# A change to a kernel

A Trainium2 kernel in raw Bass. Each change is traced through the code before it is run; then its result is given, and at the end why.

## The inputs

From the reference program:

~~~python
kernel_name = 'mk_dlrm_tower_d1_rec_r8_782db6'
~~~

The reference program's inputs, by name, type and shape:

~~~text
dense_ctx: float32 [2048, 16]
ids: int32 [2048, 32]
tbl_0: float32 [125000, 64]
tbl_1: float32 [1000, 64]
tbl_2: float32 [1000, 64]
tbl_3: float32 [1250, 64]
tbl_4: float32 [12500, 64]
tbl_5: float32 [1000, 64]
tbl_6: float32 [1250, 64]
tbl_7: float32 [12500, 64]
tbl_8: float32 [1250, 64]
tbl_9: float32 [1000, 64]
tbl_10: float32 [12500, 64]
tbl_11: float32 [1250, 64]
tbl_12: float32 [125000, 64]
tbl_13: float32 [125000, 64]
tbl_14: float32 [12500, 64]
tbl_15: float32 [12500, 64]
tbl_16: float32 [1000, 64]
tbl_17: float32 [12500, 64]
tbl_18: float32 [1000, 64]
tbl_19: float32 [1250, 64]
tbl_20: float32 [1000, 64]
tbl_21: float32 [12500, 64]
tbl_22: float32 [12500, 64]
tbl_23: float32 [1250, 64]
tbl_24: float32 [1000, 64]
tbl_25: float32 [1250, 64]
tbl_26: float32 [1000, 64]
tbl_27: float32 [1000, 64]
tbl_28: float32 [1000, 64]
tbl_29: float32 [1250, 64]
tbl_30: float32 [1000, 64]
tbl_31: float32 [1250, 64]
W_top1: float32 [544, 512]
b_top1: float32 [512]
W_top2: float32 [512, 256]
b_top2: float32 [256]
W_top3: float32 [256, 1]
L0_rec_kernels: float32 [496, 64, 64]
~~~

## The kernel

This version passes the check below.

~~~python
from contextlib import ExitStack
import concourse.bass as bass
from concourse import mybir
B, F, D = 2048, 32, 64
DENSE, H1, H2 = 16, 512, 256
P = 128
NQ = 4
QB = B // NQ
TILES = QB // P
STAGES = F // 2
GATHERS = 2 * TILES
GR = 4
PR = 7
MR = 3
def pair_index(i, j):
    return i * F - i * (i + 1) // 2 + j - i - 1
DOUBLES = []
FIRST = []
for _a in range(STAGES):
    FIRST.append(len(DOUBLES))
    DOUBLES += [(_a, _a, _m, _m) for _m in range(_a)]
    if _a % 2:
        DOUBLES.append((_a - 1, _a, _a - 1, _a))
ND = len(DOUBLES)
GROUP = 4
NG = ND // GROUP
QUADS = ND // 2
BATCH = [[("u", 2 * g), ("u", 2 * g + 1)] for g in range(NG)]
for _s, _g in enumerate((19, 22, 27, 29)):
    BATCH[_g].append(("s", _s))
BLOCK_ENDS = [1, 9, 17, 24, 31]
BLOCK_OF = [sum(g > e for e in BLOCK_ENDS) for g in range(NG)]
NB = len(BLOCK_ENDS)
ROW = {}
for _b in range(NB):
    _all = [x for g in range(NG) if BLOCK_OF[g] == _b for x in BATCH[g]]
    assert len(_all) <= 16
    for _n, _x in enumerate(_all):
        ROW[_x] = (_b, _n, len(_all))
DENSE_ROW = 16
SUMS_UPTO = [sum(1 for h in range(g + 1) for k, _ in BATCH[h] if k == "s") for g in range(NG)]
K_LOADS = [4, 4, 8] + [16] * 7
K_OF = [n for n, size in enumerate(K_LOADS) for _ in range(size)]
BEFORE, AFTER = {}, {}
def group_of_stage(q, a):
    return 14 + 32 * (q - 1) + 2 * a
for _a in range(STAGES):
    _g = 0 if _a < 3 else min(FIRST[_a] // GROUP - (_a > 5), (4 * _a - 7) // 3)
    BEFORE.setdefault((0, _g), []).append(("x", 0, _a))
for _q in range(1, NQ):
    for _n in range(H1 // P):
        AFTER.setdefault((_q, 1 + 2 * _n), []).append(("h1", _q - 1, _n))
    for _n in range(H2 // P):
        AFTER.setdefault((_q, 9 + 2 * _n), []).append(("h2", _q - 1, _n))
    AFTER.setdefault((_q, 13), []).append(("y", _q - 1, 0))
    for _a in range(STAGES):
        AFTER.setdefault(divmod(group_of_stage(_q, _a), NG), []).append(("x", _q, _a))
ORDER = [e for q in range(NQ) for g in range(NG) for e in BEFORE.get((q, g), []) + AFTER.get((q, g), [])]
PLACE = {e: n for n, e in enumerate(ORDER)}
def z_slot(q, b):
    return NB if b == 0 and q % 2 else b
def dlrm_tower(nc, ids, tables, kmat, dense_t, w1, b1, w2, b2, w3, out):
    fp32, i32 = mybir.dt.float32, mybir.dt.int32
    ALU = mybir.AluOpType
    ACT = mybir.ActivationFunctionType
    ctx = ExitStack()
    with ctx:
        def sb(name, shape, dt=fp32):
            return ctx.enter_context(nc.sbuf_tensor(name, shape, dt))
        def pb(name, shape, dt=fp32):
            return ctx.enter_context(nc.psum_tensor(name, shape, dt))
        def sem(name):
            return ctx.enter_context(nc.semaphore(name))
        k_sb = sb("k_sb", [P, ND, P])
        x_t = sb("x_t", [P, 2, STAGES, QB])
        gathered = sb("gathered", [P, GR, TILES, 2, D])
        prod = sb("prod", [P, PR, 2, QB])
        z_sb = sb("z_sb", [P, NB + 1, QB])
        w1_sb = sb("w1_sb", [P, NB, H1])
        w2_sb = sb("w2_sb", [P, H1 // P, H2])
        h1_sb = sb("h1_sb", [P, H1 // P, QB])
        h2_sb = sb("h2_sb", [P, H2 // P, QB])
        y_sb = sb("y_sb", [1, QB])
        idx = sb("idx", [P, NQ * F * TILES], i32)
        ident = sb("ident", [P, P])
        sel = sb("sel", [P, 62])
        b1_sb = sb("b1_sb", [P, H1 // P])
        b2_sb = sb("b2_sb", [P, H2 // P])
        w3_sb = sb("w3_sb", [P, H2 // P])
        m_ps = pb("m_ps", [P, MR, 2, QB])
        acc = pb("acc", [P, QB])
        tr = pb("tr", [P, QB])
        zeroed = sem("zeroed")
        consts_ready = sem("consts_ready")
        sel_zeroed = sem("sel_zeroed")
        idx_loaded = sem("idx_loaded")
        k_loaded = [sem(f"k_loaded{n}") for n in range(len(K_LOADS))]
        small_loaded = sem("small_loaded")
        weights_loaded = sem("weights_loaded")
        dense_loaded = sem("dense_loaded")
        stage_gathered = [sem(f"stage_gathered{r}") for r in range(GR)]
        tr_filled = sem("tr_filled")
        tr_kept = sem("tr_kept")
        unit_done = sem("unit_done")
        prod_ready = sem("prod_ready")
        reduced = sem("reduced")
        summed = sem("summed")
        z_kept = sem("z_kept")
        h1_summed = sem("h1_summed")
        h1_ready = sem("h1_ready")
        h2_summed = sem("h2_summed")
        h2_ready = sem("h2_ready")
        y_summed = sem("y_summed")
        y_ready = sem("y_ready")
        y_stored = sem("y_stored")
        LAST = NQ - 1
        def place(what, q, n):
            return PLACE[what, q, n] + 1
        block = ctx.enter_context(nc.Block())
        @block.gpsimd
        def _(pool):
            nc.gpsimd.memset(ident[:], 0.0).then_inc(zeroed, 1)
            pool.wait_ge(zeroed, 1)
            nc.gpsimd.affine_select(out=ident[:], in_=ident[:], compare_op=ALU.not_equal, fill=1.0,
                                    base=0, pattern=[[-1, P]], channel_multiplier=1).then_inc(consts_ready, 1)
            pool.wait_ge(idx_loaded, 16)
            for G in range(NQ * STAGES):
                q, a = divmod(G, STAGES)
                if G >= GR:
                    pool.wait_ge(tr_filled, place("x", *divmod(G - GR, STAGES)))
                for n in range(GATHERS):
                    t, f = divmod(n, 2)
                    if q:
                        pool.wait_ge(prod_ready, GROUP * (group_of_stage(q, a) - 3) + n)
                    col = ((q * STAGES + a) * 2 + f) * TILES + t
                    nc.gpsimd.indirect_dma_start(
                        out=gathered[:, G % GR, t, f, :], out_offset=None, in_=tables[2 * (STAGES - 1 - a) + f],
                        in_offset=bass.IndirectOffsetOnAxis(ap=idx[:, col:col + 1], axis=0),
                    ).then_inc(stage_gathered[G % GR], 16)
        @block.sync
        def _(sp):
            sp.dma_start(idx[:], ids).then_inc(idx_loaded, 16)
            at = 0
            for n, size in enumerate(K_LOADS):
                sp.dma_start(k_sb[:, at:at + size, :], kmat[:, at * P:(at + size) * P].rearrange("p (d n) -> p d n", n=P)).then_inc(k_loaded[n], 16)
                at += size
            sp.dma_start(b1_sb[:], b1).then_inc(small_loaded, 16)
            sp.dma_start(b2_sb[:], b2).then_inc(small_loaded, 16)
            sp.dma_start(w3_sb[:], w3).then_inc(small_loaded, 16)
            sp.dma_start(w1_sb[:], w1.rearrange("(k p) n -> p k n", p=P)).then_inc(weights_loaded, 16)
            sp.dma_start(w2_sb[:], w2.rearrange("(k p) n -> p k n", p=P)).then_inc(weights_loaded, 16)
            for q in range(NQ):
                sp.wait_ge(z_kept, q * NB + 1)
                sp.dma_start(z_sb[DENSE_ROW:DENSE_ROW + DENSE, z_slot(q, 0), :],
                             dense_t[:, q * QB:(q + 1) * QB]).then_inc(dense_loaded, 16)
                if q:
                    sp.wait_ge(tr_kept, place("y", q - 1, 0))
                    sp.dma_start(out[:, (q - 1) * QB:q * QB], y_sb[:]).then_inc(y_stored, 16)
            sp.wait_ge(y_ready, 1)
            sp.dma_start(out[:, LAST * QB:NQ * QB], y_sb[:]).then_inc(y_stored, 16)
            sp.wait_ge(y_stored, 16 * NQ)
        @block.scalar
        def _(act):
            def keep_x(q, a):
                act.wait_ge(tr_filled, place("x", q, a))
                if q >= 2 and a == 0:
                    act.wait_ge(prod_ready, (q - 1) * ND)
                    act.wait_ge(reduced, (q - 1) * QUADS)
                    act.wait_ge(summed, (q - 1) * 4)
                nc.scalar.activation(x_t[:, q % 2, a, :], tr[:], ACT.Copy).then_inc(tr_kept, 1)
            def keep_h1(q, n):
                act.wait_ge(tr_filled, place("h1", q, n))
                nc.scalar.activation(h1_sb[:, n, :], tr[:], ACT.Relu, bias=b1_sb[:, n:n + 1]).then_inc(tr_kept, 1)
            def keep_h2(q, n):
                act.wait_ge(tr_filled, place("h2", q, n))
                nc.scalar.activation(h2_sb[:, n, :], tr[:], ACT.Relu, bias=b2_sb[:, n:n + 1]).then_inc(tr_kept, 1)
            def keep_y(q):
                act.wait_ge(tr_filled, place("y", q, 0))
                if q:
                    act.wait_ge(y_stored, 16 * q)
                nc.scalar.activation(y_sb[:], tr[0:1, :], ACT.Copy).then_inc(tr_kept, 1)
            def keep(what, q, n):
                if what == "x":
                    keep_x(q, n)
                elif what == "h1":
                    keep_h1(q, n)
                elif what == "h2":
                    keep_h2(q, n)
                else:
                    keep_y(q)
            def keep_z(q, g):
                b = BLOCK_OF[g]
                act.wait_ge(reduced, q * QUADS + 2 * (g + 1))
                if SUMS_UPTO[g]:
                    act.wait_ge(summed, q * 4 + SUMS_UPTO[g])
                nc.scalar.activation(z_sb[:, z_slot(q, b), :], acc[:], ACT.Copy).then_inc(z_kept, 1)
            act.wait_ge(small_loaded, 48)
            for q in range(NQ):
                for g in range(NG):
                    for what in BEFORE.get((q, g), ()):
                        keep(*what)
                    if g - 1 in BLOCK_ENDS:
                        keep_z(q, g - 1)
                    if g == 0 and q:
                        keep_z(q - 1, NG - 1)
                    for what in AFTER.get((q, g), ()):
                        keep(*what)
            keep_z(LAST, NG - 1)
            for n in range(H1 // P):
                act.wait_ge(h1_summed, n + 1)
                nc.scalar.activation(h1_sb[:, n, :], m_ps[:, n // 2, n % 2, :], ACT.Relu,
                                     bias=b1_sb[:, n:n + 1]).then_inc(h1_ready, 1)
            for n in range(H2 // P):
                act.wait_ge(h2_summed, n + 1)
                nc.scalar.activation(h2_sb[:, n, :], m_ps[:, 2, n, :], ACT.Relu,
                                     bias=b2_sb[:, n:n + 1]).then_inc(h2_ready, 1)
            act.wait_ge(y_summed, 1)
            act.wait_ge(y_stored, 16 * LAST)
            nc.scalar.activation(y_sb[:], tr[0:1, :], ACT.Copy).then_inc(y_ready, 1)
        @block.vector
        def _(dve):
            nc.vector.memset(sel[:], 0.0).then_inc(sel_zeroed, 1)
            dve.wait_ge(sel_zeroed, 1)
            nc.vector.memset(sel[0:D, 30:31], 1.0).then_inc(consts_ready, 1)
            nc.vector.memset(sel[D:P, 31:32], 1.0).then_inc(consts_ready, 1)
            for q in range(NQ):
                for d in range(ND):
                    p, (_, _, u0, u1) = q * ND + d, DOUBLES[d]
                    dve.wait_ge(unit_done, p + 1)
                    if p >= PR:
                        dve.wait_ge(reduced, (p - PR) // 2 + 1)
                    if u0 == u1:
                        other = x_t[:, q % 2, u0, :].unsqueeze(1).to_broadcast([P, 2, QB])
                    else:
                        other = x_t[:, q % 2, u0:u1 + 1, :]
                    nc.vector.tensor_tensor(prod[:, p % PR, :, :], m_ps[:, p % MR, :, :], other, ALU.mult).then_inc(prod_ready, 1)
        @block.tensor
        def _(pe):
            pe.wait_ge(consts_ready, 3)
            def free_tr(what, q, n):
                if PLACE[what, q, n]:
                    pe.wait_ge(tr_kept, PLACE[what, q, n])
            def transpose(q, a):
                G = q * STAGES + a
                pe.wait_ge(stage_gathered[G % GR], (G // GR + 1) * GATHERS * 16)
                free_tr("x", q, a)
                for t in range(TILES):
                    last = nc.tensor.transpose(tr[:, t * P:(t + 1) * P],
                                               gathered[:, G % GR, t, :, :].rearrange("p f d -> p (f d)"), ident[:])
                last.then_inc(tr_filled, 1)
            def layer1(q, n, to, done):
                for b in range(NB):
                    last = nc.tensor.matmul(to, w1_sb[:, b, n * P:(n + 1) * P], z_sb[:, z_slot(q, b), :],
                                            start=(b == 0), stop=(b == NB - 1))
                last.then_inc(done, 1)
            def layer2(n, to, done):
                for c in range(H1 // P):
                    last = nc.tensor.matmul(to, w2_sb[:, c, n * P:(n + 1) * P], h1_sb[:, c, :],
                                            start=(c == 0), stop=(c == H1 // P - 1))
                last.then_inc(done, 1)
            def layer3(to, done):
                for c in range(H2 // P):
                    last = nc.tensor.matmul(to, w3_sb[:, c:c + 1], h2_sb[:, c, :],
                                            start=(c == 0), stop=(c == H2 // P - 1))
                last.then_inc(done, 1)
            def fill(what, q, n):
                if what == "x":
                    transpose(q, n)
                    return
                free_tr(what, q, n)
                if what == "h1":
                    if n == 0:
                        pe.wait_ge(weights_loaded, 32)
                        pe.wait_ge(z_kept, (q + 1) * NB)
                        pe.wait_ge(dense_loaded, 16 * (q + 1))
                    layer1(q, n, tr[:], tr_filled)
                elif what == "h2":
                    pe.wait_ge(tr_kept, place("h1", q, H1 // P - 1))
                    layer2(n, tr[:], tr_filled)
                else:
                    pe.wait_ge(tr_kept, place("h2", q, H2 // P - 1))
                    layer3(tr[0:1, :], tr_filled)
            def multiply(q, d):
                p, (a0, a1, _, _) = q * ND + d, DOUBLES[d]
                if q == 0:
                    pe.wait_ge(k_loaded[K_OF[d]], 16)
                if d == 0 or a1 != DOUBLES[d - 1][1]:
                    pe.wait_ge(tr_kept, place("x", q, a1))
                if p >= MR:
                    pe.wait_ge(prod_ready, p - MR + 1)
                nc.tensor.matmul(m_ps[:, p % MR, 0, :], k_sb[0:D, d, :], x_t[0:D, q % 2, a0, :], start=True, stop=True)
                nc.tensor.matmul(m_ps[:, p % MR, 1, :], k_sb[D:P, d, :], x_t[D:P, q % 2, a1, :],
                                 start=True, stop=True).then_inc(unit_done, 1)
            def reduce(q, g):
                if g == 0 or g - 1 in BLOCK_ENDS:
                    done = q * NB + BLOCK_OF[g]
                    if done:
                        pe.wait_ge(z_kept, done)
                for kind, n in BATCH[g]:
                    b, row, rows = ROW[kind, n]
                    if kind == "u":
                        pe.wait_ge(prod_ready, q * ND + 2 * n + 2)
                    else:
                        pe.wait_ge(tr_kept, place("x", q, 4 * n + 3))
                    for c in range(4):
                        data = prod[:, (q * ND + 2 * n + c // 2) % PR, c % 2, :] if kind == "u" else x_t[:, q % 2, 4 * n + c, :]
                        last = nc.tensor.matmul(acc[c * 32:c * 32 + 32, :], sel[:, 30 - 2 * row:62 - 2 * row], data,
                                                start=(row == 0), stop=(row == rows - 1))
                    last.then_inc(reduced if kind == "u" else summed, 1)
            for q in range(NQ):
                for g in range(NG):
                    for what in BEFORE.get((q, g), ()):
                        fill(*what)
                    for d in range(GROUP * g, GROUP * (g + 1)):
                        multiply(q, d)
                    if g:
                        reduce(q, g - 1)
                    elif q:
                        reduce(q - 1, NG - 1)
                    for what in AFTER.get((q, g), ()):
                        fill(*what)
            reduce(LAST, NG - 1)
            pe.wait_ge(dense_loaded, 16 * NQ)
            pe.wait_ge(z_kept, NQ * NB)
            for n in range(H1 // P):
                layer1(LAST, n, m_ps[:, n // 2, n % 2, :], h1_summed)
            pe.wait_ge(h1_ready, H1 // P)
            for n in range(H2 // P):
                layer2(n, m_ps[:, 2, n, :], h2_summed)
            pe.wait_ge(h2_ready, H2 // P)
            pe.wait_ge(tr_kept, len(ORDER))
            layer3(tr[0:1, :], y_summed)
def kernel(**inputs):
    import numpy as np
    import concourse.bacc as bacc
    from concourse.bass_utils import run_bass_kernel_spmd
    ids = np.asarray(inputs["ids"])
    k_in = np.asarray(inputs["L0_rec_kernels"])
    w1_in = np.asarray(inputs["W_top1"])
    ids_l = ids.reshape(NQ, TILES, P, STAGES, 2)[:, :, :, ::-1, :].transpose(2, 0, 3, 4, 1)
    k_l = np.zeros((P, ND, P), k_in.dtype)
    w1_l = np.zeros((NB, P, H1), w1_in.dtype)
    for d, (a0, a1, u0, u1) in enumerate(DOUBLES):
        b, row, _ = ROW["u", d // 2]
        for half, (a, u) in enumerate(((a0, u0), (a1, u1))):
            i = 2 * (STAGES - 1 - a) + half
            for t in range(2):
                j = 2 * (STAGES - 1 - u) + t
                if i == j or (u0 != u1 and t == half):
                    continue
                p = pair_index(min(i, j), max(i, j))
                k_l[half * D:half * D + D, d, t * D:t * D + D] = k_in[p] if i < j else k_in[p].T
                w1_l[b, 32 * ((d % 2) * 2 + half) + 2 * row + t] = w1_in[F + p]
    for a in range(STAGES):
        b, row, _ = ROW["s", a // 4]
        for t in range(2):
            w1_l[b, 32 * (a % 4) + 2 * row + t] = w1_in[2 * (STAGES - 1 - a) + t]
    w1_l[0, DENSE_ROW:DENSE_ROW + DENSE] = w1_in[w1_in.shape[0] - DENSE:]
    arrays = {
        "ids": np.ascontiguousarray(ids_l).reshape(P, NQ * F * TILES),
        "kmat": k_l.reshape(P, ND * P),
        "dense_t": np.ascontiguousarray(np.asarray(inputs["dense_ctx"]).T),
        "w1": w1_l.reshape(NB * P, H1),
        "b1": np.ascontiguousarray(np.asarray(inputs["b_top1"]).reshape(H1 // P, P).T),
        "w2": np.ascontiguousarray(inputs["W_top2"]),
        "b2": np.ascontiguousarray(np.asarray(inputs["b_top2"]).reshape(H2 // P, P).T),
        "w3": np.ascontiguousarray(np.asarray(inputs["W_top3"]).reshape(H2 // P, P).T),
    }
    for f in range(F):
        arrays[f"tbl_{f}"] = np.ascontiguousarray(inputs[f"tbl_{f}"])
    nc = bacc.Bacc("TRN2", target_bir_lowering=False, num_devices=1)
    aps = {name: nc.dram_tensor(f"in_{name}", a.shape, mybir.dt.from_np(a.dtype), kind="ExternalInput").ap()
           for name, a in arrays.items()}
    out = nc.dram_tensor("out_y", (1, B), mybir.dt.float32, kind="ExternalOutput").ap()
    dlrm_tower(nc, aps["ids"], [aps[f"tbl_{f}"] for f in range(F)], aps["kmat"], aps["dense_t"],
               aps["w1"], aps["b1"], aps["w2"], aps["b2"], aps["w3"], out)
    r = run_bass_kernel_spmd(nc, [{f"in_{n}": a for n, a in arrays.items()}], core_ids=[0])
    return np.asarray(r.results[0]["out_y"]).reshape(B, 1)
~~~

## The check

Each version is built for the chip and then run in the instruction-level simulator with its race detector on. The run must end, and the outputs must be finite and agree with the reference within bounds. A version can fail by a data race, a semaphore race, a deadlock, NaN or inf, wrong values, a read of memory that it has not written, or a refusal by the build. The simulator fills memory that was never written with NaN and refuses most reads of bytes that still belong to an earlier tile.

## Change 1, to the kernel above

~~~diff
--- before.py
+++ after.py
@@ -10,6 +10,7 @@
 STAGES = F // 2
 GATHERS = 2 * TILES
 GR = 4
+IN_FLIGHT = 4
 PR = 7
 MR = 3
 def pair_index(i, j):
@@ -132,6 +133,10 @@
                     t, f = divmod(n, 2)
                     if q:
                         pool.wait_ge(prod_ready, GROUP * (group_of_stage(q, a) - 3) + n)
+                    before = G * GATHERS + n - IN_FLIGHT
+                    if before >= 0:
+                        ring, back = before // GATHERS % GR, before // GATHERS // GR
+                        pool.wait_ge(stage_gathered[ring], (back * GATHERS + before % GATHERS + 1) * 16)
                     col = ((q * STAGES + a) * 2 + f) * TILES + t
                     nc.gpsimd.indirect_dma_start(
                         out=gathered[:, G % GR, t, f, :], out_offset=None, in_=tables[2 * (STAGES - 1 - a) + f],
~~~

### Trace

1. The diff, hunk by hunk.
   - Hunk 1 adds the Python constant `IN_FLIGHT = 4`. It touches no buffer.
   - Hunk 2 adds, on the GpSimd queue before each `indirect_dma_start`, a wait on `stage_gathered[ring]` for the gather issued four places earlier. It touches only the four semaphores `stage_gathered[0..3]`. No tile, bank, shape or destination index changes.

2. Constants: `QB` = 2048/4 = 512, `TILES` = 4, `GATHERS` = 8, `STAGES` = 16, and G runs 0..63, giving 512 gathers. Gather number N = 8G + n increments `stage_gathered[G % GR]` by 16. The new wait is for gather `before` = N − 4, in ring `before // 8 % 4`, with value `(back * 8 + before % 8 + 1) * 16`.

3. First trips.
   - G=0, n=0..3: `before` is −4..−1, so there is no wait and four gathers go out.
   - G=0, n=4: `before` = 0, ring 0, back 0, value 16.
   - G=0, n=7: `before` = 3, value 64.
   - G=1, n=0: `before` = 4, ring 0, value 80.
   - G=1, n=4: `before` = 8, ring 1, value 16.

   Middle trip, G=20, n=2: `before` = 158, stage 19, ring 3, back 4, value (32+6+1)·16 = 624. Last trip, G=63, n=7: `before` = 507, stage 63, ring 3, back 15, value (120+3+1)·16 = 1984. The total there is 2048. The index arithmetic names the intended gather each time.

4. Can the wait block for ever? It asks for k·16 where k gathers on that ring have already been issued by the same queue before the wait: at G=0, n=4, four are issued and 16 is asked for. In the last trip, 127 are issued on ring 3 (120 from earlier rounds plus n=0..6) and 1984 needs 124. DMAs already issued do not wait on semaphores, so each count is reached. The other waits, `tr_filled` and `prod_ready`, keep their values, and the added wait depends on nothing PE or DVE must do later. Deadlock is closed.

5. Does the data path still hold? PE consumes a slot only after `pe.wait_ge(stage_gathered[G % GR], (G // GR + 1) * GATHERS * 16)`, the full count of everything issued on that ring so far. The next round on the ring starts only after `pool.wait_ge(tr_filled, place("x", *divmod(G - GR, STAGES)))`, which PE signals after that wait and its transposes. So PE's waits have exactly one possible set of increments, and slot reuse is ordered. No data race comes from the change.

6. Is the new wait itself sound? At G=0, n=4, the queue executes `pool.wait_ge(stage_gathered[0], 16)` while gathers 0, 1, 2 and 3 are in flight, each with `.then_inc(stage_gathered[G % GR], 16)` on the same semaphore. No wait orders their increments. The Trainium skill's DMA page says that each DMA's increment is made of per-engine +1 writes, that engines finish independently, and that two DMAs in flight sharing a semaphore let a wait for an intermediate multiple pass through the later DMA's increments. It asks for one semaphore per in-flight slot. Thus 16 can be met by gather 1, or by a mixture of parts of 0..3, rather than by gather 0.

7. Does issue order on one queue rescue it? The same page says DMAs on one queue start in order but their writes are not ordered by it, and completion is not FIFO. Nor does an earlier wait help: before n=4 the queue has waited only on `idx_loaded`. The first added wait is therefore already exposed, and at n=5 the value 32 can come from any of gathers 0..4. At G=1, n=0, value 80 on ring 0 can be met while gather 4 is unfinished, since gathers 5..7 may supply it.

8. Do other partial-count waits behave the same way? `k_loaded` has one semaphore per load; `small_loaded` is waited at 48 of three loads, and `weights_loaded` at 32 of two. For `dense_loaded`, load q+1 needs `z_kept` (q+1)·5+1, which needs reduction in group 1 of q+1, issued by PE at g=2 after its wait `16 * (q + 1)` at g=1. Those counts are all exact. Among the waits on DMA semaphores, the added wait is the only one that asks for part of what is outstanding.

9. Forecast: no memory access rests on the ambiguous wait, so numbers would likely stay right, and deadlock and data race are closed by steps 4 and 5. What remains is present on every schedule, from the fifth gather: a wait on `stage_gathered[0]` at 16 with four unordered DMAs incrementing it. A race detector that checks waits against possible increments should report a semaphore race there. The residual doubt is whether it treats same-queue gathers as ordered.

Verdict before the run: it fails with a semaphore race (chance of passing: 7 in 100).

### Result

The version failed with a semaphore race.

~~~text
SemaphoreRace: Pool (I-72) waits for semaphore $117 stage_gathered0 >= 16, which can be met by Pool (I-60) (incremented it to 16) and also by Pool (I-69) (incremented it to 64): on hardware the wait may pass after either.
~~~

## Trying a fix

Step 6 found this: $117 is `stage_gathered0`, the wait for 16 is the one at G=0, n=4, and 64 is the total of the four gathers then in flight. A repair must give each in-flight place its own semaphore, and PE must then wait on all four.

~~~diff
--- before.py
+++ after.py
@@ -100,5 +100,5 @@
         weights_loaded = sem("weights_loaded")
         dense_loaded = sem("dense_loaded")
-        stage_gathered = [sem(f"stage_gathered{r}") for r in range(GR)]
+        stage_gathered = [sem(f"stage_gathered{r}") for r in range(IN_FLIGHT)]
         tr_filled = sem("tr_filled")
         tr_kept = sem("tr_kept")
@@ -136,11 +136,10 @@
                     before = G * GATHERS + n - IN_FLIGHT
                     if before >= 0:
-                        ring, back = before // GATHERS % GR, before // GATHERS // GR
-                        pool.wait_ge(stage_gathered[ring], (back * GATHERS + before % GATHERS + 1) * 16)
+                        pool.wait_ge(stage_gathered[n % IN_FLIGHT], (before // IN_FLIGHT + 1) * 16)
                     col = ((q * STAGES + a) * 2 + f) * TILES + t
                     nc.gpsimd.indirect_dma_start(
                         out=gathered[:, G % GR, t, f, :], out_offset=None, in_=tables[2 * (STAGES - 1 - a) + f],
                         in_offset=bass.IndirectOffsetOnAxis(ap=idx[:, col:col + 1], axis=0),
-                    ).then_inc(stage_gathered[G % GR], 16)
+                    ).then_inc(stage_gathered[n % IN_FLIGHT], 16)
         @block.sync
         def _(sp):
@@ -248,5 +247,6 @@
             def transpose(q, a):
                 G = q * STAGES + a
-                pe.wait_ge(stage_gathered[G % GR], (G // GR + 1) * GATHERS * 16)
+                for r in range(IN_FLIGHT):
+                    pe.wait_ge(stage_gathered[r], (G + 1) * GATHERS // IN_FLIGHT * 16)
                 free_tr("x", q, a)
                 for t in range(TILES):
~~~

Each semaphore now has one gather outstanding, so the GpSimd wait counts every increment issued on it. PE asks for 32·(G+1) on each of the four; any later increment follows a GpSimd wait for those counted, so it is safe. Each semaphore still ends at 2048, from 128 gathers. The new risk is PE's changed count, but 8 gathers divide evenly over 4 places, and slot reuse still rests on `tr_filled`. A pass is expected. Chance of passing: 93 in 100.

The patched version passed the check.

The pass confirms that one semaphore per in-flight place, with PE waiting on all four, cures the race. The patched version was not run on a chip. The limit that the change set out to impose is kept: up to four gathers may be outstanding. "A repair must give each in-flight place its own semaphore" is too strong: waiting before every fourth gather for all issued so far would also be exact, with less overlap.

## Why change 1 failed

The rule comes from the message and the Trainium skill's DMA page: a wait for part of the count that several unordered DMAs add to one semaphore does not say which finished. Before the change only PE waited on these semaphores, for the ring's full count, and `tr_filled` held back the ring's next round.

On a chip the failing wait could pass before gather 0 landed. It guards no data, since PE still waits for the full count and slot reuse for `tr_filled`, so only the in-flight limit loosens; the printed code shows no wrong result from it.

The trace in hindsight. Step 6 decided it, and the forecast in step 9 named the fault class, semaphore and value that were reported. Step 7 has one false statement: "the queue has waited only on `idx_loaded`"; it has also executed `pool.wait_ge(zeroed, 1)`, which orders no gather. The doubt in step 9, whether same-queue gathers count as ordered, is settled by the run: the checker did not take their order of issue as an order of completion. Steps 4 and 5, no deadlock and no data race, agree with the code, but the failing run stopped at the reported wait, and the pass of the patched version tests them only with its own waits.

To carry over. When a wait names an earlier DMA by a count on a semaphore that several DMAs increment, check that every increment the value does not count is ordered after the wait, or after the increments that it counts. A rolling limit of N in flight can be made exact by N semaphores dealt out in turn.
